# A change to a kernel

A Trainium2 kernel in raw Bass. Each change is traced through the code before it is run; then its result is given, and at the end why.

## The inputs

From the reference program:

~~~python
kernel_name = 'mk_xattn_seq_d2_seqx_r8_a2e3fc'
~~~

The reference program's inputs, by name, type and shape:

~~~text
x: float32 [4, 256, 256]
ctx_2048: float32 [4, 64, 256]
mask_Bx1xSxS2_ff0: float32 [4, 1, 256, 64]
L0_xattn_Wq: float32 [256, 256]
L0_xattn_bq: float32 [256]
L0_xattn_Wk: float32 [256, 64]
L0_xattn_bk: float32 [64]
L0_xattn_Wv: float32 [256, 64]
L0_xattn_bv: float32 [64]
L0_xattn_Wo: float32 [256, 256]
L0_xattn_bo: float32 [256]
L0_xattn_gamma: float32 [256]
L0_xattn_beta: float32 [256]
L1_xattn_ln1_scale: float32 [256]
L1_xattn_ln1_offset: float32 [256]
L1_xattn_wq1: float32 [256, 2048]
L1_xattn_bq1: float32 [2048]
L1_xattn_wk1: float32 [256, 2048]
L1_xattn_bk1: float32 [2048]
L1_xattn_wv1: float32 [256, 2048]
L1_xattn_bv1: float32 [2048]
L1_xattn_wo1: float32 [2048, 256]
L1_xattn_bo1: float32 [256]
L1_xattn_bias_k1: float32 [1, 1, 16, 128]
L1_xattn_bias_v1: float32 [1, 1, 16, 128]
L1_xattn_ln2_scale: float32 [256]
L1_xattn_ln2_offset: float32 [256]
L1_xattn_wq2: float32 [256, 2048]
L1_xattn_bq2: float32 [2048]
L1_xattn_wk2: float32 [256, 2048]
L1_xattn_bk2: float32 [2048]
L1_xattn_wv2: float32 [256, 2048]
L1_xattn_bv2: float32 [2048]
L1_xattn_wo2: float32 [2048, 256]
L1_xattn_bo2: float32 [256]
L1_xattn_bias_k2: float32 [1, 1, 16, 128]
L1_xattn_bias_v2: float32 [1, 1, 16, 128]
L1_xattn_ln_mlp_scale: float32 [256]
L1_xattn_ln_mlp_offset: float32 [256]
L1_xattn_w_fc1: float32 [256, 1024]
L1_xattn_b_fc1: float32 [1024]
L1_xattn_w_fc2: float32 [1024, 256]
L1_xattn_b_fc2: float32 [256]
~~~

## The kernel

This version passes the check below. Parts that the changes do not touch are left out, as marked.

~~~python
from contextlib import ExitStack
import concourse.bass as bass
from concourse import mybir
F32, F32R = mybir.dt.float32, mybir.dt.float32r
ALU = mybir.AluOpType
ACT = mybir.ActivationFunctionType
AX_X = mybir.AxisListType.X
P = 128
B, S, S2, D = 4, 256, 64, 256
DC = D // P
TILES = B * S // P
NH, KVH, HD = 32, 8, 8
# ... lines 13 to 16 left out
LAYERS, H, K = 2, 16, 128
# ... lines 18 to 22 left out
FC = F // P
HALF = 4
# ... lines 25 to 36 left out
BATCHES = ((0, 2), (0, HALF), (HALF, HALF))
BATCH_END = (2, 2 + HALF, 2 + 2 * HALF)
def build(nc, x_tok, xT_d, ctxT_d, mask_d, w0_d, cols0_d, rows_d, heads_d, bo_d, ln_d, fc1_d, bfc1_d, fc2_d,
          blockmask_d, ident_d, out_d):
    with ExitStack() as ctx:
# ... lines 42 to 55 left out
        X = sb("X", [P, TILES, D])
# ... lines 57 to 63 left out
        stats4, mv4 = sb("stats4", [P, HALF, 6]), sb("mv4", [P, HALF, 2])
        ve4, rstd4 = sb("ve4", [P, HALF]), sb("rstd4", [P, HALF])
# ... lines 66 to 85 left out
        z0 = sb("z0", [P, D])
        z1 = sb("z1", [P, D])
# ... lines 88 to 91 left out
        kTl = sb("kTl", [P, CK + 2], F32R)
        vTh = sb("vTh", [P, CK], F32R)
        bqh = sb("bqh", [P, P], F32R)
        vTl = over("vTl", [P, CK], "wk_rep")[:]
        bql = over("bql", [P, P], "wk_rep", CK)[:]
        ctxh = sb("ctxh", [P, DC, CK], F32R)
        ctxl = over("ctxl", [P, DC, CK], "ctxT")
        AC = sb("AC", [P, DC + 1, B, H, S2])
        ACb = sb("ACb", [P, DC + 1, H])
        VW = sb("VW", [P, B, HP, D])
        VWb = sb("VWb", [H + 1, D])
        ln_all = sb("ln_all", [P, (LAYERS + 1) * 4])
        xn = [sb(f"xn{i}", [P, D]) for i in range(HALF)]
        hT = [sb(f"hT{i}", [P, DC, P]) for i in range(2)]
        sx = sb("sx", [P, H, KEYS])
        pxm = sb("pxm", [P, 2, H * KEYS])
        px = pxm[:, 0, :].rearrange("p (h t) -> p h t", t=KEYS)
        pm = pxm[:, 1, 0:H * S2].rearrange("p (h t) -> p h t", t=S2)
        wh0 = [over(f"wh0_{w}", [P, W_COL], "pxm", w * H * KEYS) for w in range(2)]
        wh = [wh0 + wh0, [over(f"wh1_{w}", [P, W_COL], "scores_sb", w * W_COL) for w in range(SLOTS - 1)]
              + [over("wh1_3", [P, W_COL], "w0")]]
        wl = [over(f"wl{w}", [P, W_COL], f"ring{w}") for w in range(SLOTS)]
        pmb = sb("pmb", [P, H + 1])
        mx = sb("mx", [P, H])
        sm = sb("sm", [P, H])
        rs = sb("rs", [P, H])
        pT = pT0[:, 0:HP, :]
        pTb = sb("pTb", [H + 1, P])
        fc1 = sb("fc1", [P, DC, F])
        bfc1 = sb("bfc1", [P, FC])
        fc2 = over("fc2", [P, FC, D], "kblk", 0, F32)
        fc1h, fc1l = over("fc1h", [P, DC, F], "ring0"), over("fc1l", [P, DC, F], "fc1")
        fc2h, fc2l = over("fc2h", [P, FC, D], "ring2"), over("fc2l", [P, FC, D], "kblk")
        hTmh, hTml = over("hTmh", [P, DC, B * S], "xT"), over("hTml", [P, DC, B * S], "mask")
        gTh, gTl = over("gTh", [P, FC, HALF * P], "scores_sb"), over("gTl", [P, FC, HALF * P], "AC")
        GELUS = 4
        gelu = over("gelu", [P, GELUS, HALF * P], "AC", FC * HALF * P, F32)
        s_banks = pb("s_banks", [P, 4, 512])
        bank4 = pb("bank4", [P, 512])
        bank5 = pb("bank5", [P, 512])
        bank6 = pb("bank6", [P, 512])
        bank7 = pb("bank7", [P, 512])
        s0_ps = s_banks[:, 0, :]
        pT0_ps = s_banks[:, 1, :]
        o0_ps = s_banks[:, 2, 0:NH * VO]
        oT0_ps = s_banks[:, 3, 0:D]
        wo0_ps = s_banks[:, 3, 256:256 + D]
        q0_ps = [s_banks[:, 3, c * S:(c + 1) * S] for c in range(DC)]
        first_hT_ps = [s_banks[:, 3, i * D:(i + 1) * D] for i in range(2)]
        kT_ps = [bank4[:, 0:CK], s_banks[:, 0, 0:CK]]
        vT_ps = [bank4[:, 256:256 + CK], s_banks[:, 3, 0:CK]]
        vwb_ps = [bank4[0:H, 0:D], bank6[0:H, 0:D]]
        vw_ps = bank5[:, :].rearrange("p (b d) -> p b d", b=2)
        ac_banks = [[bank6, bank7], [s_banks[:, 1, :], s_banks[:, 2, :], bank4]]
        def ac_ps(layer, w, j):
            return ac_banks[layer][(w + j) % 2 if layer == 0 else j][:, 0:CK + 2]
        sx_ps = s_banks[:, 0:2, :]
        sxb_ps = s_banks[:, 2, 0:H]
        pTb_ps = s_banks[0:H + 1, 3, 0:P]
# ... lines 151 to 157 stand in the diff
        ctx_in, w0_in, x_in, xt0_in, xt_in, mask_in, const_in, rows_in, mlp_in = (
            sem(n) for n in ("ctx_in", "w0_in", "x_in", "xt0_in", "xt_in", "mask_in", "const_in", "rows_in", "mlp_in"))
        out_done = sem("out_done")
        fills = sem("fills")
        wkrep_done = sem("wkrep_done")
        ln_stats, ln_mv, ln_eps, ln_rstd, ln_done = (
            sem(n) for n in ("ln_stats", "ln_mv", "ln_eps", "ln_rstd", "ln_done"))
        bqs_done, kT0_mm, kT0_out, v0_mm, v0_out, q0_mm, q0_out, kblk_done = (
            sem(n) for n in ("bqs_done", "kT0_mm", "kT0_out", "v0_mm", "v0_out", "q0_mm", "q0_out", "kblk_done"))
        s0_mm, sc0_done, mx0_done, sub0_done, exp0_done = (
            sem(n) for n in ("s0_mm", "sc0_done", "mx0_done", "sub0_done", "exp0_done"))
        pT0_mm, pT0_out, pv0_mm, rden0_done, o0_done, oT0_mm, oT0_out, wo0_mm, y0_done = (
            sem(n) for n in ("pT0_mm", "pT0_out", "pv0_mm", "rden0_done", "o0_done", "oT0_mm", "oT0_out",
                             "wo0_mm", "y0_done"))
        xbo_done, z1_done, x1_done = (sem(n) for n in ("xbo_done", "z1_done", "x1_done"))
        w_in = [sem(f"w_in{w}") for w in range(SLOTS)]
        bo_in = sem("bo_in")
        kT_mm, kT_out, vT_mm, vT_out, headcols, ac_mm, ac_out, bqk_out = (
            sem(n) for n in ("kT_mm", "kT_out", "vT_mm", "vT_out", "headcols", "ac_mm", "ac_out", "bqk_out"))
        kTh_out, vTh_out, w_hi, w_lo, w_lo_dve, ctx_hi, ctx_lo = (
            sem(n) for n in ("kTh_out", "vTh_out", "w_hi", "w_lo", "w_lo_dve", "ctx_hi", "ctx_lo"))
        vw_mm, vw_out_dve, vw_out_act, vwb_mm, vwb_out = (
            sem(n) for n in ("vw_mm", "vw_out_dve", "vw_out_act", "vwb_mm", "vwb_out"))
        vwb_zero = sem("vwb_zero")
        hT_mm, hT_out, s_mm, sx_done, mx_done, sub_done, exp_done, sm_done, rs_done, pm_done = (
            sem(n) for n in ("hT_mm", "hT_out", "s_mm", "sx_done", "mx_done", "sub_done", "exp_done", "sm_done",
                             "rs_done", "pm_done"))
        half_mm, half_sx, half_mx, half_sub, half_exp, half_sm, half_rs, half_pm = (
            sem(n) for n in ("half_mm", "half_sx", "half_mx", "half_sub", "half_exp", "half_sm", "half_rs", "half_pm"))
        pT_mm, pT_out, o_mm, x_done = (sem(n) for n in ("pT_mm", "pT_out", "o_mm", "x_done"))
        hTm_mm, hTm_out, g_mm, g_out, y_mm, y_done = (
            sem(n) for n in ("hTm_mm", "hTm_out", "g_mm", "g_out", "y_mm", "y_done"))
        xb2_done = sem("xb2_done")
        fc_hi, fc_lo, hTm_hi, hTm_lo, g_hi, g_lo = (
            sem(n) for n in ("fc_hi", "fc_lo", "hTm_hi", "hTm_lo", "g_hi", "g_lo"))
        m_stats, m_mv, m_eps, m_rstd, m_done = (sem(n) for n in ("m_stats", "m_mv", "m_eps", "m_rstd", "m_done"))
        def fc_quarter(q):
            if q < DC:
                return fc1l[:, q], fc1[:, q], fc1h[:, q]
            at = slice((q - DC) * FC // 2, (q - DC + 1) * FC // 2)
            return fc2l[:, at], fc2[:, at], fc2h[:, at]
        block = ctx.enter_context(nc.Block())
        ROUNDS = LAYERS * H // SLOTS
# ... lines 201 to 233 left out
        def _(pool):
# ... lines 235 to 267 left out
            def x_plus_bo(i):
                at = X[:, bass.ds(i, 1), :].rearrange("p a d -> p (a d)")
                pool.tensor_tensor(at, at, rows[:, 0:D], ALU.add).then_inc(xbo_done, 1)
            def gamma_beta(i):
                pool.wait_ge(ln_done, i + 1)
                pool.tensor_tensor(z1[:], z0[:], rows[:, D:2 * D], ALU.mult).then_inc(z1_done, 1)
                pool.wait_ge(z1_done, i + 1)
                pool.tensor_tensor(pool_carrier[:], ones[:, 0:1], ones[:, 0:1], ALU.mult)
                pool.tensor_tensor(X[:, bass.ds(i, 1), :].rearrange("p a d -> p (a d)"), z1[:], rows[:, 2 * D:3 * D],
                                   ALU.add).then_inc(x1_done, 1)
            def low_parts(h, w, layer=0):
                pool.wait_ge(w_hi, 2 * h + 2)
                n = W_COL if layer == 0 else W_POOL
                pool.tensor_tensor(wl[w][:, 0:n], ring[w][:, 0:n], wh[layer][w][:, 0:n].bitcast(F32), ALU.subtract)\
                    .then_inc(w_lo, 1)
                pool.tensor_tensor(cols_lo[w][:], ring[w][:, W_COL:W_N], cols_hi[w][:].bitcast(F32),
                                   ALU.subtract).then_inc(w_lo, 1)
# ... lines 285 to 315 left out
            for c in range(DC):
                pool.wait_ge(ctx_hi, c + 1)
                pool.wait_ge(v0_mm, 1)
                pool.tensor_tensor(ctxl[:, c], ctxT[:, c], ctxh[:, c].bitcast(F32), ALU.subtract).then_inc(ctx_lo, 1)
            pool.wait_ge(const_in, 32)
            pool.wait_ge(kT0_out, DC)
            pair0(0, first=True)
            with pool.Fori(1, B - 1) as b:
                pair0(b)
            pair0(B - 1, last=True)
            rstd_of(TILES - 1, eps0[:])
            gamma_beta(TILES - 1)
            with pool.Fori(2, TILES + 1) as n:
                rstd_of(ln_of1(n), eps1[:])
            low_parts(H, 0, 1)
            head_columns(H, 0)
            rstd_of(ln_of1(TILES + 1), eps1[:])
            low_parts(H + 1, 1, 1)
            with pool.Fori(SLOTS, LAYERS * SLOTS - 1) as r:
                for w in range(SLOTS):
                    head_columns(r * SLOTS + w + 1, (w + 1) % SLOTS)
                    low_parts(r * SLOTS + w + 2, (w + 2) % SLOTS, 1)
            for w in range(1, SLOTS):
                head_columns(LAYERS * H - SLOTS + w, w)
                if w + 1 < SLOTS:
                    low_parts(LAYERS * H - SLOTS + w + 1, w + 1, 1)
            for n in range(TILES + 2, TILES + 6):
                rstd_of(ln_of1(n), eps1[:])
                q = n - TILES - 2
                pool.wait_ge(fc_hi, q + 1)
                low, w, high = fc_quarter(q)
                pool.tensor_tensor(low, w, high.bitcast(F32), ALU.subtract).then_inc(fc_lo, 1)
            for n in range(TILES + 6, LAYERS * TILES):
                rstd_of(ln_of1(n), eps1[:])
            def hTm_low(i):
                pool.wait_ge(hTm_hi, i + 1)
                at = slice(i * P, (i + 1) * P)
                pool.tensor_tensor(hTml[:, :, at], hT[i % 2][:], hTmh[:, :, at].bitcast(F32), ALU.subtract)\
                    .then_inc(hTm_lo, 1)
            def x_plus_b2(i):
                pool.tensor_tensor(X[:, i, :], X[:, i, :], rows[:, 3 * D:4 * D], ALU.add).then_inc(xb2_done, 1)
            for half in range(TILES // HALF):
                batch_rstd(half + 1)
                for i in range(half * HALF, (half + 1) * HALF):
                    hTm_low(i)
                pool.wait_ge(m_done, BATCH_END[half + 1])
                for i in range(half * HALF, (half + 1) * HALF):
                    x_plus_b2(i)
        @block.scalar
        def _(act):
            act.dma_start(cols0[:], cols0_d).then_inc(const_in, 16)
            act.dma_start(blockmask[:], blockmask_d).then_inc(const_in, 16)
            act.dma_start(xT[:, :, 0:S], xT_d[:, :, 0:S]).then_inc(xt0_in, 16)
            for c in range(DC):
                act.wait_ge(ctx_in, 16)
                nc.scalar.copy(ctxh[:, c], ctxT[:, c]).then_inc(ctx_hi, 1)
            act.wait_ge(const_in, 32)
            nc.scalar.mul(bq_s[:], cols0[:, 0:DC], SCALE0).then_inc(bqs_done, 1)
            for c in range(DC):
                act.wait_ge(kT0_mm, c + 1)
                nc.scalar.activation(kT0[:, c], s_banks[:, c, 0:CK], ACT.Identity,
                                     bias=cols0[:, DC + c:DC + c + 1]).then_inc(kT0_out, 1)
            def q_out(b):
                if some(b):
                    act.wait_ge(s0_mm, 2 * QUARTERS * b)
                act.wait_ge(q0_mm, DC * b + DC)
                for c in range(DC):
                    nc.scalar.activation(qT0[:, c], q0_ps[c], ACT.Identity, bias=bq_s[:, c:c + 1],
                                         scale=SCALE0).then_inc(q0_out, 1)
            def exp0(i, p):
                act.wait_ge(sub0_done, i + 1)
                nc.scalar.activation(sc0[p], sc0[p], ACT.Exp).then_inc(exp0_done, 1)
            def pT0_copy(i, g):
# ... lines 389 to 391 left out
                nc.scalar.copy(pT0[:, 4 * g:4 * g + 4], pT0_ps.rearrange("p (j t) -> p j t", j=4))\
                    .then_inc(pT0_out, 1)
            def oT0_copy(i):
                act.wait_ge(oT0_mm, i + 1)
                nc.scalar.copy(oT0[:], oT0_ps.rearrange("p (c t) -> p c t", c=DC)).then_inc(oT0_out, 1)
            def high_parts(h, w, layer=0):
# ... lines 398 to 400 left out
                nc.scalar.copy(wh[layer][w][:], ring[w][:, 0:W_COL]).then_inc(w_hi, 1)
                nc.scalar.copy(cols_hi[w][:], ring[w][:, W_COL:W_N]).then_inc(w_hi, 1)
# ... lines 403 to 414 left out
            def bqk_copy(h, hh, w, layer=0):
                act.wait_ge(ac_mm, 3 * h + DC + 1)
                ps = ac_ps(layer, w, DC)
                nc.scalar.copy(AC[:, DC, :, hh, :].rearrange("p b a t -> p b (a t)"),
                               ps[:, 0:CK].rearrange("p (b t) -> p b t", b=B)).then_inc(bqk_out, 1)
                nc.scalar.copy(ACb[:, DC, hh], ps[:, CK:CK + 1]).then_inc(bqk_out, 1)
            def vw_odd(h, hp, w):
                act.wait_ge(vw_mm, h + 1)
                rows_to = slice(S2 * (w % 2), S2 * (w % 2) + S2)
                nc.scalar.copy(VW[rows_to, 1::2, hp, :], vw_ps[S2:P]).then_inc(vw_out_act, 1)
            def hT_out_of(ps, n, p, layer):
                at = 4 * layer
                for c in range(DC):
                    nc.scalar.activation(hT[p][:, c], ps[:, c * P:(c + 1) * P], ACT.Identity,
                                         bias=ln_all[:, at + DC + c:at + DC + c + 1],
                                         scale=ln_all[:, at + c:at + c + 1]).then_inc(hT_out, 1)
# ... lines 431 to 466 left out
            kT_copy(0, 0)
            exp0(0, 0)
            tile0(0, 0, first=True)
            tile0(0, 1, first=True)
            with act.Fori(1, B - 1) as b:
                tile0(b, 0)
                tile0(b, 1)
            tile0(B - 1, 0, last=True)
            tile0(B - 1, 1, last=True)
            def hT_copies(n, p, layer):
                act.wait_ge(hT_mm, n + 1)
                act.wait_ge(s_mm, n - 1)
                hT_out_of(hT_ps, n, p, layer)
            def exp1(n):
                act.wait_ge(sub_done, n + 1)
                nc.scalar.activation(px[:], sx[:], ACT.Exp, scale=SCALE1).then_inc(exp_done, 1)
            def pT_copies(n):
                for g in range(2):
                    act.wait_ge(pT_mm, 3 * n + g + 1)
                    if g == 0 and some(n):
                        act.wait_ge(o_mm, n)
                    nc.scalar.copy(pT[:, 4 * g:4 * g + 4], pT_ps[g][:, :].rearrange("p (j t) -> p j t", j=4))\
                        .then_inc(pT_out, 1)
                act.wait_ge(pT_mm, 3 * n + 3)
                nc.scalar.copy(pTb[:], pTb_ps).then_inc(pT_out, 1)
            def hTm_copies(i):
                act.wait_ge(hTm_mm, i + 2)
                at = 4 * LAYERS
                for t in range(i, i + 2):
# ... lines 496 to 502 stand in the diff
                    nc.scalar.copy(hTmh[:, :, t * P:(t + 1) * P], hT[t % 2][:]).then_inc(hTm_hi, 1)
            def fc_high(q):
                act.wait_ge(mlp_in, 48)
                low, w, high = fc_quarter(q)
                nc.scalar.copy(high, w).then_inc(fc_hi, 1)
            def attention(layer):
                def pair(n, first=False, last=False):
                    for p in range(2):
                        if last and p == 0 and layer + 1 < LAYERS:
                            high_parts((layer + 1) * H, 0, layer + 1)
                        if last and p == 1 and layer + 1 < LAYERS:
                            kT_copy((layer + 1) * H, 0, layer + 1)
                            high_parts((layer + 1) * H + 1, 1, layer + 1)
                        if first and p == 0:
                            act.wait_ge(half_sub, layer + 1)
                            nc.scalar.activation(px[:, 0:HP], sx[:, 0:HP], ACT.Exp, scale=SCALE1).then_inc(half_exp, 1)
                            act.wait_ge(sub_done, n + 1)
# ... lines 520 to 525 stand in the diff
                            if first and layer + 1 == LAYERS:
                                fc_high(2 * p)
                                fc_high(2 * p + 1)
# ... lines 529 to 535 stand in the diff
                    oT0_copy(TILES - 1)
                vw_odd((layer + 1) * H - 1, HP - 1, SLOTS - 1)
                pair(n0, first=True)
                with act.Fori(1, B - 1) as b:
                    pair(b * 2 + n0)
                pair(n0 + TILES - 2, last=True)
            attention(0)
            def round1(r, last=False):
                for w in range(SLOTS):
                    h, at = r * SLOTS + w, (r - SLOTS) * SLOTS + w
                    if not (last and w >= SLOTS - 2):
                        high_parts(h + 2, (w + 2) % SLOTS, 1)
                    bqk_copy(h, bass.ds(at, 1), w, 1)
                    if not (last and w == SLOTS - 1):
                        kT_copy(h + 1, (w + 1) % SLOTS, 1)
                        vw_odd(h, (r - SLOTS) * 2 + w // 2, w)
                        vT_copy(h + 1, (w + 1) % SLOTS, 1)
            vT_copy(H, 0, 1)
            with act.Fori(SLOTS, LAYERS * SLOTS - 1) as r:
                round1(r)
            round1(LAYERS * SLOTS - 1, last=True)
# ... lines 557 to 564 stand in the diff
                        act.wait_ge(g_lo, k - GELUS + 1)
                    nc.scalar.activation(gelu[:, k % GELUS], g_ps[f % 2], ACT.Gelu, bias=bfc1[:, f:f + 1])\
                        .then_inc(g_out, 1)
        @block.vector
        def _(dve):
            dve.wait_ge(w0_in, 16)
            for c in range(DC):
                nc.vector.tensor_copy(
                    wk_rep[:, c].rearrange("p (k g d) -> p k g d", k=KVH, g=G),
                    w0[:, c, D:D + KVH * HD].rearrange("p (k d) -> p k d", k=KVH).unsqueeze(2)
                    .to_broadcast([P, KVH, G, HD])).then_inc(wkrep_done, 1)
            dve.wait_ge(const_in, 32)
            for c in range(DC):
                dve.wait_ge(kT0_out, c + 1)
                nc.vector.tensor_tensor(
                    kblk[:, c], kT0[:, c, 0:S2].unsqueeze(1).to_broadcast([P, NHC, S2]),
                    blockmask[:, :].unsqueeze(2).to_broadcast([P, NHC, S2]), ALU.mult).then_inc(kblk_done, 1)
            def tile_of(i):
                return X[:, bass.ds(i, 1), :].rearrange("p a d -> p (a d)")
            def ln_moments(x, n):
                if some(n):
                    dve.wait_ge(ln_done, n)
                nc.vector.bn_stats(stats[:], x).then_inc(ln_stats, 1)
                dve.wait_ge(ln_stats, n + 1)
                nc.vector.tensor_copy(carrier[:], stats[:, 0:1])
                nc.vector.bn_aggr(mv[:], stats[:]).then_inc(ln_mv, 1)
            def ln_normal(out, x, n):
                dve.wait_ge(ln_rstd, n + 1)
                nc.vector.tensor_scalar(out, x, mv[:, 0:1], rstd[:], ALU.subtract, ALU.mult).then_inc(ln_done, 1)
            def batch_moments(k):
                first, n = BATCHES[k]
                done = BATCH_END[k] - n
                if k:
                    dve.wait_ge(m_mv, done)
                for j in range(n):
                    nc.vector.bn_stats(stats4[:, j, :], tile_of(first + j)).then_inc(m_stats, 1)
                if k:
                    dve.wait_ge(m_done, done)
                for j in range(n):
                    dve.wait_ge(m_stats, done + j + 1)
                    nc.vector.bn_aggr(mv4[:, j, :], stats4[:, j, :]).then_inc(m_mv, 1)
            def batch_normal(k):
                first, n = BATCHES[k]
                dve.wait_ge(m_rstd, k + 1)
                for j in range(n):
                    if k == 1:
                        dve.wait_ge(hT_mm, LAYERS * TILES)
                    elif k == 2:
                        dve.wait_ge(hTm_mm, j + 1)
                    nc.vector.tensor_scalar(xn[j][:], tile_of(first + j), mv4[:, j, 0:1], rstd4[:, j:j + 1],
                                            ALU.subtract, ALU.mult).then_inc(m_done, 1)
# ... lines 616 to 628 left out
            def sub0(i, p):
                dve.wait_ge(mx0_done, i + 1)
                nc.vector.tensor_tensor(
                    sc0[p].rearrange("p (h t) -> p h t", t=S2), sc0[p].rearrange("p (h t) -> p h t", t=S2),
                    mx0[:].unsqueeze(2).to_broadcast([P, NH, S2]), ALU.subtract).then_inc(sub0_done, 1)
# ... lines 634 to 649 left out
            def normal0(i):
                if some(i):
                    dve.wait_ge(z1_done, i)
                ln_normal(z0[:], y0[:], i)
# ... lines 654 to 659 left out
            def kT_low(h, w, layer=0):
                dve.wait_ge(kTh_out, h + 1)
                nc.vector.scalar_tensor_tensor(kTl[:, 0:CK], kT_ps[layer], ring[w][:, W_COL:W_COL + 1],
                                               kTh[:, 0:CK].bitcast(F32), ALU.add, ALU.subtract).then_inc(kT_out, 1)
            def vT_low(h, w, layer=0):
                dve.wait_ge(vTh_out, h + 1)
                nc.vector.scalar_tensor_tensor(vTl, vT_ps[layer], ring[w][:, W_COL + 3:W_COL + 4],
                                               vTh[:].bitcast(F32), ALU.add, ALU.subtract).then_inc(vT_out, 1)
            def low_parts(h, w):
                dve.wait_ge(w_hi, 2 * h + 1)
                nc.vector.tensor_tensor(wl[w][:, W_POOL:], ring[w][:, W_POOL:W_COL],
                                        wh[1][w][:, W_POOL:].bitcast(F32), ALU.subtract).then_inc(w_lo_dve, 1)
# ... lines 672 to 681 left out
            def tile0(b, p, first=False, last=False):
# ... lines 683 to 692 left out
                if not next_tile:
                    dve.wait_ge(x1_done, 2)
                    batch_moments(0)
# ... lines 696 to 710 left out
                if not next_tile:
                    batch_normal(0)
# ... lines 713 to 733 left out
            v_ps = s_banks[:, 2, 0:B * KVH * HD].rearrange("p (b k d) -> p b k d", b=B, k=KVH)
            bv = rows[:, 4 * D:].rearrange("p (k d) -> p k d", k=KVH).unsqueeze(1).to_broadcast([P, B, KVH, HD])
            for half in range(2):
                part = slice(S2 * half, S2 * half + S2)
                nc.vector.tensor_tensor(vblk[part, :, :, VO * half:VO * half + HD], v_ps[part], bv[part], ALU.add)\
# ... lines 739 to 746 left out
            def scores_out(n, b):
                dve.wait_ge(s_mm, n + 1)
                nc.vector.tensor_tensor(
                    sx[:, :, 0:S2], sx_ps.rearrange("p r (j t) -> p (r j) t", t=S2),
                    AC[:, DC, bass.ds(b, 1)].rearrange("p a h t -> p (a h) t"), ALU.add).then_inc(sx_done, 1)
                nc.vector.tensor_tensor(sx[:, :, S2:KEYS], sxb_ps.unsqueeze(2), ACb[:, DC, :].unsqueeze(2), ALU.add)\
                    .then_inc(sx_done, 1)
                dve.wait_ge(sx_done, 2 * n + 2)
                nc.vector.tensor_reduce(mx[:], sx[:], AX_X, ALU.max).then_inc(mx_done, 1)
                dve.wait_ge(mx_done, n + 1)
                nc.vector.tensor_tensor(sx[:], sx[:], mx[:].unsqueeze(2).to_broadcast([P, H, KEYS]), ALU.subtract)\
# ... lines 758 to 771 left out
            def first_tile(layer, between):
                n = layer * TILES
                h0, h1 = slice(0, HP), slice(HP, H)
                def add_bqk(h, half, done):
                    nc.vector.tensor_tensor(sx[:, h, 0:S2], sx_ps[:, half].rearrange("p (j t) -> p j t", t=S2),
# ... lines 777 to 779 left out
                def subtract(h, done):
                    nc.vector.tensor_tensor(sx[:, h, :], sx[:, h, :], mx[:, h].unsqueeze(2).to_broadcast([P, HP, KEYS]),
                                            ALU.subtract).then_inc(done, 1)
# ... lines 783 to 791 left out
                nc.vector.tensor_tensor(sx[:, :, S2:KEYS], sxb_ps.unsqueeze(2), ACb[:, DC, :].unsqueeze(2), ALU.add)\
                    .then_inc(sx_done, 1)
                add_bqk(h0, 0, half_sx)
                dve.wait_ge(sx_done, 2 * n + 1)
# ... lines 796 to 798 left out
                add_bqk(h1, 1, sx_done)
                dve.wait_ge(half_mx, layer + 1)
                subtract(h0, half_sub)
                dve.wait_ge(sx_done, 2 * n + 2)
                maximum(h1, mx_done)
                dve.wait_ge(mx_done, n + 1)
                subtract(h1, sub_done)
# ... lines 806 to 809 left out
                nc.vector.reciprocal(rs[:, h0], sm[:, h0]).then_inc(half_rs, 1)
                if some(n):
                    dve.wait_ge(pT_mm, 3 * n)
                dve.wait_ge(half_rs, layer + 1)
                divide(h0, half_pm)
                dve.wait_ge(exp_done, n + 1)
                total(h1, sm_done)
                dve.wait_ge(sm_done, n + 1)
                nc.vector.reciprocal(rs[:, h1], sm[:, h1]).then_inc(rs_done, 1)
                dve.wait_ge(rs_done, n + 1)
                divide(h1, pm_done)
            def x_add(n, i):
                dve.wait_ge(o_mm, n + 1)
                nc.vector.tensor_tensor(tile_of(i), tile_of(i), o_ps, ALU.add).then_inc(x_done, 1)
            def attention(layer):
                n0 = layer * TILES
                heads = layer * H + H
                def pair(b, first=False, last=False):
                    for p in range(2):
                        i = 2 * b + p
                        n = n0 + i
                        mlp = last and layer + 1 == LAYERS
                        ahead = p if last else i + 2
                        if first and p == 0:
                            def last_head():
                                if layer == 0:
                                    vwb_add(heads - 1, layer)
                                vw_even(heads - 1, HP - 1, SLOTS - 1)
                            first_tile(layer, last_head)
                            if layer == 0:
# ... lines 840 to 850 stand in the diff
                            kT_low(heads, 0, layer + 1)
                        if not (first and p == 0):
                            sums(n)
                        if not mlp:
                            dve.wait_ge(hT_mm, n + 1)
                            ln_normal(xn[p][:], tile_of(ahead), ln_of1(n + 2))
                        if not (first and p == 0):
                            weights(n)
                        if last and p == 1 and not mlp:
                            low_parts(heads, 0)
                            low_parts(heads + 1, 1)
                            for j in range(DC):
# ... lines 863 to 870 stand in the diff
                pair(B - 1, last=True)
                if layer + 1 < LAYERS:
                    x_add(n0 + TILES - 1, TILES - 1)
            attention(0)
            dve.wait_ge(x_done, TILES)
            nc.vector.memset(VWb[0:H, :], 0.0).then_inc(vwb_zero, 1)
            dve.wait_ge(vwb_zero, 1)
            def round1(r, last=False):
                for w in range(SLOTS):
                    h, at = r * SLOTS + w, (r - SLOTS) * SLOTS + w
                    if not (last and w >= SLOTS - 2):
                        low_parts(h + 2, (w + 2) % SLOTS)
                    if not (last and w == SLOTS - 1):
                        kT_low(h + 1, (w + 1) % SLOTS, 1)
                    vwb_add(h, 1)
                    if not (last and w == SLOTS - 1):
                        vw_even(h, (r - SLOTS) * 2 + w // 2, w)
                        ac_copy(h + 1, bass.ds(at + 1, 1), (w + 1) % SLOTS, 0, 1)
                        vT_low(h + 1, (w + 1) % SLOTS, 1)
                        ac_copy(h + 1, bass.ds(at + 1, 1), (w + 1) % SLOTS, 1, 1)
            vT_low(H, 0, 1)
            with dve.Fori(SLOTS, LAYERS * SLOTS - 1) as r:
                round1(r)
            round1(LAYERS * SLOTS - 1, last=True)
            attention(1)
            def gelu_parts(k):
                f = k % FC
                dve.wait_ge(g_out, k + 1)
                if k == FC:
                    dve.wait_ge(y_mm, HALF)
                nc.vector.tensor_copy(gTh[:, f], gelu[:, k % GELUS]).then_inc(g_hi, 1)
                dve.wait_ge(g_hi, k + 1)
                nc.vector.tensor_tensor(gTl[:, f], gelu[:, k % GELUS], gTh[:, f].bitcast(F32), ALU.subtract)\
# ... lines 904 to 910 left out
            x_add(LAYERS * TILES - 1, TILES - 1)
            dve.wait_ge(x_done, LAYERS * TILES)
            batch_moments(2)
            gelu_parts(2)
            batch_normal(2)
            for f in range(3, FC):
                gelu_parts(f)
            for i in range(HALF):
# ... lines 919 to 921 left out
            for i in range(HALF, TILES):
                y_out(i)
        @block.tensor
        def _(pe):
# ... lines 926 to 933 left out
            for _ in range(WARM_UPS):
                mm(bank7[:, 0:P], ones[:], ones[:])
# ... lines 936 to 938 left out
            for m in range(DC):
                for c in range(DC):
                    last = mm(s_banks[:, m, 0:CK], wk_rep[:, c, m * P:(m + 1) * P], ctxT[:, c], c, DC)
# ... lines 942 to 955 left out
            for b in range(B):
                for half in range(2):
                    for c in range(DC):
                        last = mm(s_banks[S2 * half:S2 * half + S2, 2, b * KVH * HD:(b + 1) * KVH * HD],
# ... lines 960 to 962 left out
            def s0(i, p, q):
# ... lines 964 to 970 left out
                c, half = q // 2, q % 2
                mm(s0_ps, qT0[:, c, p * P:(p + 1) * P],
                   kblk[:, c, half * QH:(half + 1) * QH, :].rearrange("p h t -> p (h t)")).then_inc(s0_mm, 1)
# ... lines 974 to 1008 left out
            def col(layer, w, at, n=P):
                return wh[layer][w][:, at:at + n], wl[w][:, at:at + n]
# ... lines 1011 to 1027 left out
            def ac(h, w, j, layer=0):
# ... lines 1029 to 1033 left out
                elif layer == 1:
                    pe.wait_ge(bqk_out, 2 * h)
                elif j == DC:
                    pe.wait_ge(ac_out, 4 * h + 2)
                elif some(h):
# ... lines 1039 to 1048 left out
            def vw(h, w, layer=0):
# ... lines 1050 to 1053 left out
                for pair_of in range(2):
                    at = slice(pair_of * P, (pair_of + 1) * P)
                    last = mm3(vw_ps[:, pair_of], (vTh[:, at], vTl[:, at]), col(layer, w, W_O, D),
# ... lines 1057 to 1127 left out
            def hT_turn_ahead(n, p):
                pe.wait_ge(hT_out, DC * n)
                hT_turn(hT_ps, n, p)
            def scores(n, p, b):
                pe.wait_ge(hT_out, DC * n + DC)
                if some(n):
                    pe.wait_ge(sx_done, 2 * n)
                for half in range(2):
                    for c in range(DC):
                        mm(sx_ps[:, half], hT[p][:, c],
                           AC[:, c, bass.ds(b, 1), half * HP:(half + 1) * HP, :].rearrange("p a h t -> p (a h t)"),
                           c, DC)
                for c in range(DC):
                    last = mm(sxb_ps, hT[p][:, c], ACb[:, c, :], c, DC)
                last.then_inc(s_mm, 1)
            def first_scores(layer):
                n = layer * TILES
                pe.wait_ge(hT_out, DC * n + DC)
                if some(n):
                    pe.wait_ge(sx_done, 2 * n)
                for c in range(DC):
                    mm(sxb_ps, hT[0][:, c], ACb[:, c, :], c, DC)
                for half in range(2):
                    for c in range(DC):
                        last = mm(sx_ps[:, half], hT[0][:, c],
                                  AC[:, c, 0, half * HP:(half + 1) * HP, :].rearrange("p h t -> p (h t)"), c, DC)
                    last.then_inc(s_mm if half else half_mm, 1)
            def weights_turn(n, first=False):
                if first:
                    pe.wait_ge(half_pm, n // TILES * 2 + 2)
                else:
                    pe.wait_ge(pm_done, 2 * n + 2)
                if some(n):
                    pe.wait_ge(pT_out, 3 * n)
                for g in range(2):
                    if first and g == 1:
                        pe.wait_ge(pm_done, 2 * n + 2)
                    for j in range(4):
                        hp = 4 * g + j
                        last = nc.tensor.transpose(pT_ps[g][:, j * P:(j + 1) * P],
                                                   pm[:, 2 * hp:2 * hp + 2, :].rearrange("p h t -> p (h t)"), ident[:])
                    last.then_inc(pT_mm, 1)
                if first:
                    pe.wait_ge(y0_done, TILES)
                nc.tensor.transpose(pTb_ps, pmb[:], ident[:]).then_inc(pT_mm, 1)
            def values(n, b, halfway=None):
                if some(n):
                    pe.wait_ge(x_done, n)
                for hp in range(HP):
                    if halfway and hp == HP // 2:
                        halfway()
                    if hp % 4 == 0:
                        pe.wait_ge(pT_out, 3 * n + hp // 4 + 1)
                    mm(o_ps, pT[:, hp], VW[:, bass.ds(b, 1), hp, :].rearrange("p a d -> p (a d)"), hp, HP + 1)
                pe.wait_ge(pT_out, 3 * n + 3)
                mm(o_ps, pTb[:], VWb[:], HP, HP + 1).then_inc(o_mm, 1)
# ... lines 1184 to 1197 stand in the diff
                if f == 0:
                    pe.wait_ge(fc_lo, 4)
                    pe.wait_ge(hTm_lo, (half + 1) * HALF)
                if half or f >= 2:
                    pe.wait_ge(g_out, half * FC + f - 1)
                for c in range(DC):
                    w, t = slice(f * P, (f + 1) * P), slice(half * HALF * P, (half + 1) * HALF * P)
                    last = mm3(g_ps[f % 2], (fc1h[:, c, w], fc1l[:, c, w]), (hTmh[:, c, t], hTml[:, c, t]), c, DC)
                last.then_inc(g_mm, 1)
            def attention(layer):
                n0 = layer * TILES
                heads = layer * H + H
                def pair(b, first=False, last=False):
                    n = n0 + 2 * b
# ... lines 1212 to 1217 stand in the diff
                                pe.wait_ge(vwb_out, heads)
                                pe.wait_ge(vw_out_dve, heads)
                                pe.wait_ge(vw_out_act, heads)
                                pe.wait_ge(bo_in, 16 * layer + 16)
                        elif not last:
                            scores(n + 2, 0, b + 1)
                        elif not mlp:
# ... lines 1225 to 1242 stand in the diff
                if layer == 0:
                    pe.wait_ge(o0_done, TILES)
                first_scores(layer)
                if layer == 0:
                    pe.wait_ge(hT_out, 2 * DC)
                    turn_o0(TILES - 1, 1, B)
                    vwb(heads - 1, SLOTS - 1, layer)
                vw(heads - 1, SLOTS - 1, layer)
                if layer == 0:
                    wo0(TILES - 1)
                pair(0, first=True)
                with pe.Fori(1, B - 1) as b:
                    pair(b)
                pair(B - 1, last=True)
            attention(0)
            def round1(r, last=False):
                for w in range(SLOTS):
                    h = r * SLOTS + w
                    ac(h, w, DC, 1)
                    if not (last and w == SLOTS - 1):
                        keys(h + 1, (w + 1) % SLOTS, 1)
                    pe.wait_ge(x_done, TILES)
                    vwb(h, w, 1)
                    if not (last and w == SLOTS - 1):
                        vw(h, w, 1)
                        vals(h + 1, (w + 1) % SLOTS, 1)
                        for j in range(DC):
                            ac(h + 1, (w + 1) % SLOTS, j, 1)
            vals(H, 0, 1)
            with pe.Fori(SLOTS, LAYERS * SLOTS - 1) as r:
                round1(r)
            round1(LAYERS * SLOTS - 1, last=True)
# ... lines 1275 to 1282 stand in the diff
                    if i >= 2:
                        pe.wait_ge(y_done, i - 1)
                    for f in range(FC):
                        if j == 0:
                            pe.wait_ge(g_lo, half * FC + f + 1)
                        t = slice(j * P, (j + 1) * P)
                        last = mm3(y_ps[i % 2], (gTh[:, f, t], gTl[:, f, t]), (fc2h[:, f], fc2l[:, f]), f, FC)
                    last.then_inc(y_mm, 1)
def kernel(**inputs):
    import numpy as np
    import concourse.bacc as _bacc
    from concourse.bass_utils import run_bass_kernel_spmd as _run
    a = {n: np.asarray(v) for n, v in inputs.items()}
    def columns(v):
        return v.reshape(-1, P).T
    def rows_by_chunk(w):
        return w.reshape(DC, P, -1).transpose(1, 0, 2)
    x, c = a["x"], a["ctx_2048"]
    p0, p1 = "L0_xattn_", "L1_xattn_"
    bk_rep = np.broadcast_to(a[p0 + "bk"].reshape(KVH, 1, HD), (KVH, G, HD)).reshape(-1)
    heads = np.zeros((LAYERS, H, P, W_N), np.float32)
    for i in range(LAYERS):
        def get(name):
            return a[f"{p1}{name}{i + 1}"]
        for at, name in ((W_K, "wk"), (W_V, "wv")):
            heads[i, :, :, at:at + D] = get(name).reshape(DC, P, H, K).transpose(2, 1, 0, 3).reshape(H, P, D)
        heads[i, :, :, W_QT:W_QT + D] = get("wq").reshape(D, H, K).transpose(1, 2, 0)
        heads[i, :, :, W_O:W_O + D] = get("wo").reshape(H, K, D)
        for h in range(H):
            heads[i, h, :, W_BV + h] = get("bias_v").reshape(H, K)[h]
# ... lines 1313 to 1317 left out
    arrays = {
# ... lines 1319 to 1325 left out
        "heads": heads.reshape(LAYERS * H, P, W_N),
        "bo": np.stack([a[f"{p1}bo{i + 1}"] for i in range(LAYERS)]),
# ... lines 1328 to 1346 left out
~~~

## The check

Each version is built for the chip and then run in the instruction-level simulator with its race detector on. The run must end, and the outputs must be finite and agree with the reference within bounds. A version can fail by a data race, a semaphore race, a deadlock, NaN or inf, wrong values, a read of memory that it has not written, or a refusal by the build. The simulator fills memory that was never written with NaN and refuses most reads of bytes that still belong to an earlier tile.

## Change 1, to the kernel above

~~~diff
--- before.py
+++ after.py
@@ -151,7 +151,7 @@
         pT_ps = [bank4, bank5]
         o_ps = bank6[:, 0:D]
         hT_ps = bank7[:, 0:D]
-        hTm_ps = [bank7[:, 0:D], bank7[:, D:2 * D], s_banks[:, 2, 0:D], s_banks[:, 2, D:2 * D]]
+        hTm_ps = [[bank7, bank7, bank7, s_banks[:, 2, :]][i // 2][:, i % 2 * D:(i % 2 + 1) * D] for i in range(TILES)]
         g_ps = [s_banks[:, 0, :], s_banks[:, 1, :]]
         y_ps = [bank4[:, 0:D], bank5[:, 0:D]]
         ident_in, bv_in, ln_in = (sem(n) for n in ("ident_in", "bv_in", "ln_in"))
@@ -496,7 +496,7 @@
                     if t >= 2:
                         act.wait_ge(hTm_lo, t - 1)
                     for c in range(DC):
-                        nc.scalar.activation(hT[t % 2][:, c], hTm_ps[t % HALF][:, c * P:(c + 1) * P],
+                        nc.scalar.activation(hT[t % 2][:, c], hTm_ps[t][:, c * P:(c + 1) * P],
                                              ACT.Identity, bias=ln_all[:, at + DC + c:at + DC + c + 1],
                                              scale=ln_all[:, at + c:at + c + 1]).then_inc(hTm_out, 1)
                     act.wait_ge(hTm_out, DC * (t + 1))
@@ -520,6 +520,8 @@
                             nc.scalar.activation(px[:, HP:], sx[:, HP:], ACT.Exp, scale=SCALE1).then_inc(exp_done, 1)
                         else:
                             exp1(n + p)
+                        if last and p == 0 and layer + 1 == LAYERS:
+                            hTm_copies(0)
                         pT_copies(n + p)
                         if not last:
                             hT_copies(n + p + 2, p, layer)
@@ -529,7 +531,6 @@
                         elif layer + 1 < LAYERS:
                             hT_copies(n + p + 2, p, layer + 1)
                         elif p == 0:
-                            hTm_copies(0)
                             hTm_copies(2)
                 n0 = layer * TILES
                 if layer == 0:
@@ -557,8 +558,8 @@
             attention(1)
             for half in range(TILES // HALF):
                 for f in range(FC):
-                    if half == 0 and f in (4, 6):
-                        hTm_copies(f)
+                    if half == 0 and f >= 6:
+                        hTm_copies(2 * f - 8)
                     k = half * FC + f
                     act.wait_ge(g_mm, k + 1)
                     if k >= GELUS:
@@ -840,11 +841,13 @@
                                 residual0(TILES - 1)
                                 normal0(TILES - 1)
                         else:
+                            if mlp and p == 0:
+                                batch_moments(1)
                             scores_out(n, b)
                         if layer == 0 and first and p == 1:
                             dve.wait_ge(x1_done, TILES)
                         if mlp and p == 0:
-                            batch_moments(1)
+                            batch_normal(1)
                         if not mlp:
                             ln_moments(tile_of(ahead), ln_of1(n + 2))
                         if last and p == 1 and not mlp:
@@ -863,8 +866,6 @@
                                 ac_copy(heads, slice(0, 1), 0, j, layer + 1)
                         if not (first and p == 0):
                             x_add(n - 1, i - 1)
-                        if mlp and p == 0:
-                            batch_normal(1)
                 pair(0, first=True)
                 with dve.Fori(1, B - 1) as b:
                     pair(b)
@@ -1184,14 +1185,14 @@
             def hTm_turn(i):
                 if i == 0:
                     pe.wait_ge(hT_out, LAYERS * TILES * DC)
-                elif i == 2:
+                elif i < 6:
+                    pe.wait_ge(hTm_out, DC * i)
+                else:
                     pe.wait_ge(sx_done, 2 * LAYERS * TILES)
-                else:
-                    pe.wait_ge(hTm_out, DC * (i - 2))
                 for t in range(i, i + 2):
                     pe.wait_ge(m_done, BATCH_END[0] + t + 1)
                     for c in range(DC):
-                        last = nc.tensor.transpose(hTm_ps[t % HALF][:, c * P:(c + 1) * P],
+                        last = nc.tensor.transpose(hTm_ps[t][:, c * P:(c + 1) * P],
                                                    xn[t % HALF][:, c * P:(c + 1) * P], ident[:])
                     last.then_inc(hTm_mm, 1)
             def fc1_product(half, f):
@@ -1212,6 +1213,8 @@
                     mlp = last and layer + 1 == LAYERS
                     for p in range(2):
                         if p == 0:
+                            if mlp:
+                                hTm_turn(0)
                             scores(n + 1, 1, b)
                             if first:
                                 pe.wait_ge(bqk_out, 2 * heads)
@@ -1225,18 +1228,19 @@
                             for j in range(DC):
                                 ac(heads, 0, j, layer + 1)
                         weights_turn(n + p, first and p == 0)
-                        if not mlp:
+                        late = first and p == 0
+                        if not mlp and not late:
                             hT_turn_ahead(n + p + 2, p)
                         if last and p == 0 and not mlp:
                             pe.wait_ge(sx_done, 2 * n + 4)
                             keys(heads, 0, layer + 1)
                         if mlp and p == 0:
-                            hTm_turn(0)
-                            values(n + p, b, halfway=lambda: hTm_turn(2))
+                            hTm_turn(2)
+                            values(n + p, b)
                             for f in range(2):
                                 fc1_product(0, f)
                         else:
-                            values(n + p, b)
+                            values(n + p, b, halfway=(lambda: hT_turn_ahead(n + 2, 0)) if late else None)
                 pe.wait_ge(ac_out, 4 * heads)
                 pe.wait_ge(vwb_out, heads - 1)
                 pe.wait_ge(vT_out, heads)
@@ -1275,8 +1279,8 @@
             attention(1)
             for half in range(TILES // HALF):
                 for f in range(0 if half else 2, FC):
-                    if half == 0 and f in (4, 6):
-                        hTm_turn(f)
+                    if half == 0 and f >= 6:
+                        hTm_turn(2 * f - 8)
                     fc1_product(half, f)
                 for j in range(HALF):
                     i = half * HALF + j
~~~

### Trace

1. The diff in order.
- `hTm_ps`: eight entries. Tiles 0 to 5 alternate the halves of bank7, and tiles 6 and 7 use the halves of `s_banks[:, 2]`.
- ACT `hTm_copies`: index `t` instead of `t % HALF`.
- ACT `pair`: `hTm_copies(0)` moves from after `pT_copies(14)` to before it. `hTm_copies(2)` stays after.
- ACT MLP loop: `f in (4, 6)` becomes `f >= 6`, argument `2 * f - 8`.
- DVE `pair`: `batch_moments(1)` moves before `scores_out`, and `batch_normal(1)` moves from after `x_add` to right after `scores_out`.
- PE `hTm_turn`: waits on `hTm_out` for i = 2 and 4, and on `sx_done` for 6.
- PE `pair`: `hTm_turn(0)` goes before `scores(n + 1, 1, b)`; `hTm_turn(2)` goes before `values`; the first pair's `hT_turn_ahead(n + 2, 0)` goes halfway into `values`.
- PE MLP loop: `hTm_turn(4)` at f = 6 and `hTm_turn(6)` at f = 7.

2. `hTm_ps` geometry. D = 256, so each entry is 256 fp32 columns, 1 KiB, two per 2 KiB bank. `i // 2` runs 0 to 3 over four list entries, so the index is in range. Does the new reuse of bank7 overwrite tiles not yet drained? `hTm_turn(2)` waits `hTm_out` >= 4, both chunks of tiles 0 and 1. `hTm_turn(4)` waits 8, tiles 0 to 3. Both halves are drained before each rewrite, so this closes. `hTm_turn(0)` follows `hT_ps` in bank7: its wait `hT_out` >= 2*8*2 = 32 covers tile 15's copies. Tiles 6 and 7 land on the bank holding `sxb_ps`; `sx_done` >= 32 covers the last read there.

3. DVE moments in the last pair, n = 14, tiles 0 to 3 of X. Is layer 1's addition to tile 3 (n = 11) ordered before `bn_stats`? PE `values(12)` waits `x_done` >= 12, then raises `o_mm` to 13. DVE's `x_add(12)`, run at n = 13, waits `o_mm` >= 13. That lies before the last pair on DVE, so tile 3 is complete. `batch_moments(1)` waits `m_mv` and `m_done` >= 2, from batch 0. Closed.

4. `batch_normal(1)` waits `m_rstd` >= 2 and `hT_mm` >= 16. PE issued the turn of tile 15 in the pair at n = 12, so 16 is reachable and all old reads of `xn` are finished. Pool's `batch_rstd(1)` follows `rstd_of` calls for earlier tiles and the `fc_lo` subtractions in its printed order. No cycle is seen.

5. PE at the last pair, p = 0: `hTm_turn(0)` waits `m_done` >= 2 + 0 + 1 = 3, then 4. Could it deadlock with `scores(15)` behind it? DVE reaches `batch_normal(1)` after `scores_out(14)`, which needs `s_mm` >= 15. PE produced that in the preceding pair through `scores(n + 2, 0, b + 1)`. `scores(15)` then waits `sx_done` >= 30, given by the same `scores_out(14)`. There is no cycle.

6. ACT at the last pair, p = 0: `exp1(14)`, then `hTm_copies(0)`, then `pT_copies(14)`. `hTm_copies(0)` begins `act.wait_ge(hTm_mm, i + 2)`, that is 2. In `hTm_turn`, `last.then_inc(hTm_mm, 1)` counts one per tile, so 2 means that both transposed tiles are in PSUM.

7. What does `hTm_copies(0)` overwrite? It writes `hT[t % 2][:, c]`: t = 0 writes `hT[0]`, t = 1 writes `hT[1]`. The attention operands live in the same buffers: tile 14 in `hT[0]`, tile 15 in `hT[1]`. `scores(14, 0, ...)` ran on PE before the last pair and so precedes `hTm_turn(0)`. The Trainium skill's TensorE page states that MATMULs start and complete in program order, so `hTm_mm` >= 2 covers the reads of `hT[0]`.

8. Now `hT[1]`. `scores(n + 1, 1, b)` is `scores(15, 1, 3)`, which reads `hT[1][:, c]` in `mm(sx_ps[:, half], hT[p][:, c], ...)` for both halves and again in `mm(sxb_ps, hT[p][:, c], ACb...)`. PE issues it after `hTm_turn(0)`. Does any ACT wait cover it before t = 1 writes `hT[1]`?
- `act.wait_ge(hTm_mm, 2)` is met by instructions in front of `scores(15)`.
- `if t >= 2: act.wait_ge(hTm_lo, t - 1)` is not taken for t = 0 or 1.
- `act.wait_ge(hTm_out, DC * (t + 1))` is ACT's own increment, 2 after t = 0.
- `exp1(14)` waited `sub_done` >= 15, which follows `s_mm` >= 15 and not 16.
- Compare `hT_copies`, which has `act.wait_ge(s_mm, n - 1)` for exactly this reuse; `hTm_copies` has none.
In the old order `hTm_turn(0)` came after `scores(15)` and `weights_turn(14)`, so `hTm_mm` >= 2 implied that the reads were finished. The move takes that implication away.

9. Is the overlap real in time? After `hTm_turn(0)`, PE finds `sx_done` >= 30 already met, because `scores_out(14)` precedes `batch_normal(1)` on DVE. It then streams four 512-column products and the `sxb` products. Meanwhile ACT does two 128-column activations, one copy into `hTmh`, and then writes `hT[1]`. The half-1 and `sxb` matmuls may still be reading it. Whatever the timing, no semaphore path joins the last read to that write. An unordered SBUF read and write follows.

10. Remaining places. The late `hT_turn_ahead(n0 + 2, 0)` inside `values`: bank6 accumulates `o_ps` and bank7 takes the transpose. The skill's PSUM page says that `first_mm` clears only the accessed bank, so `o_ps` keeps its bits. ACT's `pT_copies(n0)` does not depend on it, and `hT_copies(n0 + 2)` comes after. No cycle is seen.

11. The late turns. F's definition is left out; with FC = 8, f = 6 and 7 give 4 and 6 on both PE and ACT, in the same order. `hTm_copies(4)` waits `hTm_lo` >= 3 and then 4, from Pool's first half. t = 6 waits 5, which Pool reaches after `m_done` >= 6. `batch_normal(2)` waits `hTm_mm` >= j + 1, already 4. This closes if FC is 8.

12. Weighing. The waits are satisfiable, the banks are drained before reuse, and the operands keep legal engines. The one fault is the write of `hT[1]` by `hTm_copies(0)` at t = 1 against `scores(15)`. It is unordered on every schedule, and a race detector meets it before any wrong number reaches the output. Wrong values would be the secondary symptom. The forecast is a data race on `hT[1]` between ScalarE and TensorE.

Verdict before the run: it fails with a data race (chance of passing: 4 in 100).

### Result

The version failed with a data race.

~~~text
RaceCondition: Single-core race (core 0)
WRITE(hT1) without proper synchronization with prior op READ(hT1) which is PE instruction #1711, but this WRITE is only synchronized with PE instructions through #1706.
Prior Instruction I-5364 :  PE Matmult out=[dt.float32@s_banks_set+1024:[[2048, 128], [1, 16]]] in=[dt.float32@ACb_set:[[48, 128], [1, 16]], dt.float32@hT1_set:[[256, 128], [1, 128]]] start_tensor_calc=True stop_tensor_calc=False tile_size=(128, 128) tile_position=(0, 0) 
Current Instruction I-1573 : ACT Activation out=[dt.float32@hT1_set:[[256, 128], [1, 128]]] in=[dt.float32@bank7_set+256:[[512, 128], [1, 128]], dt.float32@ln_all_set+10:[[12, 128], [1, 1]], dt.float32@ln_all_set+8:[[12, 128], [1, 1]], 0] func=ActivationFunctionType.Identity  update:S[hTm_out]++1
~~~

## Trying a fix

Step 8 holds: PE #1711 is the first `sxb_ps` product of `scores(15)`; ACT's `hT[1]` write is ordered only through #1706. It needs `s_mm` >= 16. The same slip: `hTm_turn(2)` lost `sx_done` >= 32, which kept `fc1_product(0, 0)` behind `scores_out(15)`'s reads of `s_banks` 0 and 1.

~~~diff
--- before.py
+++ after.py
@@ -496,4 +496,6 @@
                     if t >= 2:
                         act.wait_ge(hTm_lo, t - 1)
+                    elif t == 1:
+                        act.wait_ge(s_mm, LAYERS * TILES)
                     for c in range(DC):
                         nc.scalar.activation(hT[t % 2][:, c], hTm_ps[t][:, c * P:(c + 1) * P],
@@ -1238,4 +1240,5 @@
                             hTm_turn(2)
                             values(n + p, b)
+                            pe.wait_ge(sx_done, 2 * LAYERS * TILES)
                             for f in range(2):
                                 fc1_product(0, f)
~~~

`s_mm` reaches 16 only when `scores(15)` has read `hT[1]`, before PE needs tile 1's `hTm_out`. `sx_done` reaches 32 after `scores_out(15)`, which needs nothing from PE beyond `values(14)`, so neither wait should close a cycle. It also guards `AC` before `gelu` overlays it. The remaining risk lies in left-out lines around the moved batch and the late first-pair turn, whose former implied orderings cannot all be recounted. Chance of passing: 85 in 100.

The patched version passed the check.

With the two waits in place, the run reported no fault and no deadlock; the patched version was not run on a chip. It cures the `hT[1]` fault. No run tested the `sx_done` hunk alone, and no message showed the fault it answers, so only the code supports it. The sentence that it also guards `AC` does not hold, taking FC = 8 and the offset of `over` in elements: `gelu` then covers columns 4096 to 6143 of `AC`, while `scores_out(15)` reads `AC[:, DC, 3]`, from column 11264 on, and PE's own reads of `AC` already stand in front of `g_mm`. Given up: ACT holds tile 1's write, and `pT_copies(14)` behind it, until `scores(15)` ends. The `sx_done` wait in `hTm_turn(6)` is now redundant.

## Why change 1 failed

The rule is that a semaphore wait covers only the instructions that carry the counted increments and what is ordered before them. The Trainium skill's architecture page says that engines run in parallel and synchronize only through semaphores. Before the change `hTm_turn(0)` stood after `scores(15)`, so `hTm_mm` >= 2 carried the order.

The second rule is that a moved wait stops guarding what still runs before its new place. `sx_done` >= 32 stood in `hTm_turn(2)`, in front of `fc1_product(0, 0)`; the change left it only for `hTm_turn(6)`. No run showed this fault.

That page calls unsynchronized access a real hazard, so a chip could feed overwritten columns to tile 15's scores; not run.

The trace in hindsight. Step 8 decided it, with step 7 naming the two buffers. Step 12 is false in "The one fault is the write of `hT[1]`" and in "the banks are drained before reuse". The change also took `sx_done` >= 32 out of `hTm_turn(2)`, and step 2 tested the moved wait for `sxb_ps` alone, not for `g_ps` in banks 0 and 1. `fc1_product(0, 0)` waits only `fc_lo` >= 4 and `hTm_lo` >= 4 itself, and `values(14)` in front of it needs `x_done` >= 14, which DVE gives before `scores_out(15)`. So bank 0 could be overwritten under that read. The patched version puts the wait back there; no run tested that fault alone. Step 11 rests on FC = 8, which is left out.

To carry over. When a producer moves ahead of other work on its queue, list what its semaphore used to imply about that work, and check every buffer that the consumer overwrites. When a wait moves to a later call, check each access between its old place and its new one, and find what else orders it.
